# A change to a kernel

A Trainium2 kernel in Tile for eight cores. Each change is traced through the code before it is run; then its result is given, and at the end why.

## The inputs

From the reference program:

~~~python
kernel_name = 'mk_sandwich_d1_jaxref_r8_aa481d'
_drawn_inputs = setup_float32
def setup_float32(seed: int=0):
    np.random.seed(seed)
    _w = jnp.asarray
    def _L0_attn_setup():
        import jax, jax.numpy as jnp
        import numpy as np
        B, N, C = (2, 256, 128)
        H = 16
        D = C // H
        key = jax.random.key(0)
        ks = jax.random.split(key, 5)
        s = 0.02
        return {'x': jax.random.normal(ks[0], (B, N, C), dtype=jnp.float32), 'qkv_w': jax.random.normal(ks[1], (C, 3 * C), dtype=jnp.float32) * s, 'qkv_b': jax.random.normal(ks[2], (3 * C,), dtype=jnp.float32) * s, 'proj_w': jax.random.normal(ks[3], (C, C), dtype=jnp.float32) * s, 'proj_b': jax.random.normal(ks[4], (C,), dtype=jnp.float32) * s}
    _L0_attn_in = _L0_attn_setup()
    def _L0_ffn_setup():
        import jax, jax.numpy as jnp
        import numpy as np
        D_IN, D_HID = (128, 512)
        def _ternary(key, shape):
            return jax.random.randint(key, shape, -1, 2).astype(jnp.float32)
        def _tlin(x, w, s):
            return jnp.einsum('bsi,oi->bso', x, w) * s
        key = jax.random.key(0)
        ks = jax.random.split(key, 12)
        inv = lambda fan: 1.0 / np.sqrt(fan).astype(np.float32)
        return {'x': jax.random.normal(ks[0], (4, 256, D_IN), dtype=jnp.float32), 'w1_w': _ternary(ks[1], (D_HID, D_IN)), 'w1_s': jax.random.uniform(ks[2], (D_HID,), dtype=jnp.float32) * inv(D_IN), 'w2_w': _ternary(ks[3], (D_HID, D_IN)), 'w2_s': jax.random.uniform(ks[4], (D_HID,), dtype=jnp.float32) * inv(D_IN), 'h1_w': _ternary(ks[5], (D_HID, D_HID)), 'h1_s': jax.random.uniform(ks[6], (D_HID,), dtype=jnp.float32) * inv(D_HID), 'h2_w': _ternary(ks[7], (D_HID, D_HID)), 'h2_s': jax.random.uniform(ks[8], (D_HID,), dtype=jnp.float32) * inv(D_HID), 'w3_w': _ternary(ks[9], (D_IN, D_HID)), 'w3_s': jax.random.uniform(ks[10], (D_IN,), dtype=jnp.float32) * inv(D_HID)}
    _L0_ffn_in = _L0_ffn_setup()
    _d = {'L0_attn_x': _L0_attn_in['x'], 'L0_attn_qkv_w': _L0_attn_in['qkv_w'], 'L0_attn_qkv_b': _L0_attn_in['qkv_b'], 'L0_attn_proj_w': _L0_attn_in['proj_w'], 'L0_attn_proj_b': _L0_attn_in['proj_b'], 'L0_ffn_w1_w': _L0_ffn_in['w1_w'], 'L0_ffn_w1_s': _L0_ffn_in['w1_s'], 'L0_ffn_w2_w': _L0_ffn_in['w2_w'], 'L0_ffn_w2_s': _L0_ffn_in['w2_s'], 'L0_ffn_h1_w': _L0_ffn_in['h1_w'], 'L0_ffn_h1_s': _L0_ffn_in['h1_s'], 'L0_ffn_h2_w': _L0_ffn_in['h2_w'], 'L0_ffn_h2_s': _L0_ffn_in['h2_s'], 'L0_ffn_w3_w': _L0_ffn_in['w3_w'], 'L0_ffn_w3_s': _L0_ffn_in['w3_s']}
    _x0 = _d['L0_attn_x']
    _d['L0_attn_x'] = jax.random.normal(jax.random.fold_in(jax.random.key(0), 1), (16, 512, 128), dtype=_x0.dtype)
    del _x0
    return _d
def setup_float32(seed=0):
    import zlib
    import numpy as np
    out = dict(_drawn_inputs(seed))
    spreads = {}
    factors = {}
    for name, (base, spread) in spreads.items():
        noise = np.random.default_rng([zlib.crc32(name.encode()), seed]).standard_normal(out[name].shape)
        drawn = base * np.exp(spread * noise) if base else spread * noise
        out[name] = jnp.asarray(drawn.astype(out[name].dtype))
    for name, factor in factors.items():
        out[name] = (out[name] * factor).astype(out[name].dtype)
    return out
def setup_inputs():
    return {k: jnp.asarray(v).astype(jnp.bfloat16) for k, v in setup_float32(0).items()}
~~~

## The kernel

This version passes the check below.

~~~python
import numpy as np
import concourse.bass as bass
import concourse.tile as tile
from concourse import mybir
from concourse.libnrt import PhysicalAddress
from concourse.replica_groups import get_cc_xor_peer_info
from concourse.libnrt import get_dma_mask_from_physical, logical_to_physical_core_id
from concourse.masks import make_identity
F32 = mybir.dt.float32
BF = mybir.dt.bfloat16
I32 = mybir.dt.int32
AF = mybir.ActivationFunctionType
OP = mybir.AluOpType
ET = mybir.EngineType
AX = mybir.AxisListType
P = 128
C = 128
H = 16
D = 8
EPS = 1e-5
SCALE = float(D) ** -0.5
SAFE = 70.0
UNITS = ((0, 0, (0, 1)), (0, 1, (0, 1)), (1, 0, (0, 1)), (1, 1, (0, 1)))
SB = 3
MB = 1
def input_shard_spec():
    return {"L0_attn_x": (("core_a", "core_b", "hbm"), None, None)}
def kernel(tc, ins, outs):
    nc = tc.nc
    x_in = ins["L0_attn_x"]
    out = outs[0]
    import contextlib
    es = contextlib.ExitStack()
    with es:
        cst = es.enter_context(tc.sbuf_pool(name="cst", bufs=1))
        wk = es.enter_context(tc.sbuf_pool(name="wk", bufs=3))
        ptp = es.enter_context(tc.sbuf_pool(name="ptp", bufs=6))
        ps_s = es.enter_context(tc.psum_pool(name="ps_s", bufs=SB))
        ps_o = es.enter_context(tc.psum_pool(name="ps_o", bufs=1))
        ps_m = es.enter_context(tc.psum_pool(name="ps_m", bufs=MB))
        es.enter_context(tc.manual_schedule(engines={ET.Activation}))
        x_sb = [cst.tile([P, 2, 2, C], BF, name=f"x{b}") for b in range(2)]
        wqkv = cst.tile([P, 384], BF, name="wqkv")
        brow0 = cst.tile([1, 384], BF, name="brow0")
        bvB = cst.tile([P, 128], BF, name="bvB")
        pbB = cst.tile([P, 128], BF, name="pbB")
        projw = cst.tile([P, 128], BF, name="projw")
        qkvb = ins["L0_attn_qkv_b"]
        nc.sync.dma_start(out=x_sb[0][:], in_=x_in[0, :, :].rearrange("(u p t) c -> p u t c", u=2, t=2))
        nc.scalar.dma_start(out=wqkv[:], in_=ins["L0_attn_qkv_w"][:, :])
        nc.scalar.dma_start(out=brow0[:], in_=qkvb[:].unsqueeze(0))
        nc.sync.dma_start(out=x_sb[1][:], in_=x_in[1, :, :].rearrange("(u p t) c -> p u t c", u=2, t=2))
        nc.gpsimd.dma_start(out=bvB[:], in_=qkvb[256:384].unsqueeze(0).broadcast_to([P, 128]))
        nc.gpsimd.dma_start(out=pbB[:], in_=ins["L0_attn_proj_b"][:].unsqueeze(0).broadcast_to([P, 128]))
        wnat = {}
        snat = {}
        for nm, o, i in (("w1", 512, 128), ("w2", 512, 128), ("h1", 512, 512), ("h2", 512, 512), ("w3", 128, 512)):
            oc = o // P
            wnat[nm] = cst.tile([P, oc, i], BF, name=f"wn_{nm}")
            snat[nm] = cst.tile([P, oc], BF, name=f"sn_{nm}")
            nc.sync.dma_start(out=wnat[nm][:], in_=ins[f"L0_ffn_{nm}_w"][:, :].rearrange("(p oc) i -> p oc i", oc=oc))
            nc.sync.dma_start(out=snat[nm][:], in_=ins[f"L0_ffn_{nm}_s"][:].rearrange("(p oc) -> p oc", oc=oc))
            if nm == "w2":
                nc.sync.dma_start(out=projw[:], in_=ins["L0_attn_proj_w"][:, :])
        ident = cst.tile([P, P], BF, name="ident")
        make_identity(nc, ident[:])
        nhalf = cst.tile([P, 4], F32, name="nhalf")
        nc.gpsimd.memset(nhalf[:], -0.5)
        one1 = cst.tile([1, 1], BF, name="one1")
        nc.vector.memset(one1[:], 1.0)
        onec = cst.tile([P, 1], BF, name="onec")
        nc.vector.memset(onec[:], 1.0)
        wqk = cst.tile([P, 2, 4, P], BF, name="wqk")
        nc.vector.memset(wqk[:], 0.0)
        brow = cst.tile([1, 2, 4, P], BF, name="brow")
        nc.vector.memset(brow[:], 0.0)
        nc.vector.memset(brow[:, 1, :, :].rearrange("p j (i e) -> p (j i) e", i=4)[:, :, D:D + 1], 1.0)
        negmax = [cst.tile([P, 4, 512], BF, name=f"negmax{b}") for b in range(2)]
        vaug = [cst.tile([P, 4, H, D + 1], BF, name=f"vaug{b}") for b in range(2)]
        for b in range(2):
            nc.vector.memset(negmax[b][:], 0.0)
            nc.vector.memset(vaug[b][:, :, :, D:D + 1], 1.0)
        def rstd_of(mv, n):
            r = wk.tile([P, n, 1], F32, name="rs")
            ve = wk.tile([P, n, 1], F32, name="ve")
            nc.gpsimd.tensor_scalar(ve[:], mv[:, :, 1:2], EPS, None, op0=OP.add)
            nc.gpsimd.tensor_tensor(r[:], ve[:], nhalf[:, 0:n].unsqueeze(2), op=OP.pow)
            return r
        def stats(srcs):
            n = len(srcs)
            st = wk.tile([P, n, 6], F32, name="st")
            mv = wk.tile([P, n, 2], F32, name="mv")
            for k, s in enumerate(srcs):
                nc.vector.bn_stats(st[:, k, :], s)
            for k in range(n):
                nc.vector.bn_aggr(mv[:, k, :], st[:, k, :])
            return mv, rstd_of(mv, n)
        def layer_norm(b):
            mv, r = stats([x_sb[b][:, u, t, :] for u in range(2) for t in range(2)])
            xn = cst.tile([P, 4, C], BF, name=f"xn{b}")
            for k in range(4):
                eng = nc.gpsimd if k % 2 else nc.vector
                eng.tensor_scalar(xn[:, k, :], x_sb[b][:, k // 2, k % 2, :], mv[:, k, 0:1], r[:, k, :], op0=OP.subtract, op1=OP.mult)
            return xn
        xn = [None, None]
        xn[0] = layer_norm(0)
        for s in range(2):
            nc.scalar.copy(
                wqk[:, s, :, :].rearrange("p j (i e) -> p j i e", i=4)[:, :, :, 0:D],
                wqkv[:, s * 128:(s + 1) * 128].rearrange("p (j i e) -> p j i e", j=4, i=4),
            )
        wsq = cst.tile([P, 256], BF, name="wsq")
        nc.scalar.activation(wsq[:], wqkv[:, 0:256], AF.Square)
        bsq = cst.tile([1, 256], BF, name="bsq")
        nc.scalar.activation(bsq[:], brow0[:, 0:256], AF.Square)
        for s in range(2):
            nc.scalar.copy(
                brow[:, s, :, :].rearrange("p j (i e) -> p j i e", i=4)[:, :, :, 0:D],
                brow0[:, s * 128:(s + 1) * 128].rearrange("p (j i e) -> p j i e", j=4, i=4),
            )
        cps = ps_m.tile([1, 256], F32, name="m")
        nc.tensor.matmul(cps[:], lhsT=onec[:], rhs=wsq[:], start=True, stop=False)
        nc.tensor.matmul(cps[:], lhsT=one1[:], rhs=bsq[:], start=False, stop=True)
        hn = cst.tile([1, 32], F32, name="hn")
        nc.vector.tensor_reduce(hn[:], cps[:].rearrange("p (g e) -> p g e", e=D), axis=AX.X, op=OP.add)
        hp = cst.tile([1, 16], F32, name="hp")
        nc.vector.tensor_tensor(hp[:], hn[:, 0:16], hn[:, 16:32], op=OP.mult)
        hm = cst.tile([1, 1], F32, name="hm")
        nc.vector.reduce_max(hm[:], hp[:], axis=AX.X)
        flag = cst.tile([1, 1], I32, name="flag")
        limit = (SAFE / (129.0 * SCALE)) ** 2
        nc.vector.tensor_scalar(flag[:], hm[:], limit, None, op0=OP.is_gt)
        unsafe = nc.values_load(flag[0:1, 0:1], engines=[ET.PE, ET.DVE], min_val=0, max_val=1)
        bcol = cst.tile([P, 8], F32, name="bcol")
        bps = ps_m.tile([P, 8], F32, name="m")
        for s in range(2):
            for j in range(4):
                nc.tensor.matmul(bps[:, s * 4 + j:s * 4 + j + 1], lhsT=brow[:, s, j, :], rhs=one1[:], start=True, stop=True)
        nc.vector.tensor_copy(bcol[:], bps[:])
        qT = [[cst.tile([P, 512], BF, name=f"qT{b}{j}") for j in range(4)] for b in range(2)]
        kT = [[cst.tile([P, 512], BF, name=f"kT{b}{j}") for j in range(4)] for b in range(2)]
        def transposed(b):
            tp = ps_m.tile([P, 512], BF, name="m")
            for k in range(4):
                nc.tensor.transpose(tp[:, k * P:(k + 1) * P], xn[b][:, k, :], ident[:])
            xnT = wk.tile([P, 512], BF, name="xnT")
            nc.vector.tensor_copy(xnT[:], tp[:])
            return xnT
        def qk(b, j, xnT, kact=False, slow=False):
            pq = ps_s.tile([P, 2, 512], F32, name="s")
            for s in range(2):
                nc.tensor.matmul(pq[:, s, :], lhsT=wqk[:, s, j, :], rhs=xnT[:], start=True, stop=True)
            if slow:
                nc.vector.tensor_scalar(qT[b][j][:], pq[:, 0, :], bcol[:, j:j + 1], None, op0=OP.add)
            else:
                nc.vector.scalar_tensor_tensor(qT[b][j][:], pq[:, 0, :], bcol[:, j:j + 1], negmax[b][:, j, :], op0=OP.add, op1=OP.add)
            if kact:
                nc.scalar.activation(kT[b][j][:], pq[:, 1, :], AF.Identity, bias=bcol[:, 4 + j:5 + j])
            else:
                nc.vector.tensor_scalar(kT[b][j][:], pq[:, 1, :], bcol[:, 4 + j:5 + j], None, op0=OP.add)
        def vproj(b, xnT):
            pv = ps_m.tile([P, 512], F32, name="m")
            for k in range(4):
                nc.tensor.matmul(pv[:, k * P:(k + 1) * P], lhsT=xnT[:, k * P:(k + 1) * P], rhs=wqkv[:, 256:384], start=True, stop=True)
            nc.vector.tensor_tensor(
                vaug[b][:, :, :, 0:D], pv[:].rearrange("p (k h e) -> p k h e", k=4, e=D),
                bvB[:].rearrange("p (h e) -> p h e", e=D).unsqueeze(1).broadcast_to([P, 4, H, D]), op=OP.add)
        def row_max(b):
            with tc.If(unsafe):
                xnT = transposed(b)
                for j in range(4):
                    qk(b, j, xnT, slow=True)
                mx = wk.tile([P, 4, 4, 4], F32, name="mx")
                for j in range(4):
                    for t in range(4):
                        for ip in range(2):
                            ps = ps_s.tile([P, 2, 512], F32, name="s")
                            for k in range(2):
                                i = ip * 2 + k
                                nc.tensor.matmul(ps[:, k, :], lhsT=qT[b][j][32 * i:32 * i + 32, t * P:(t + 1) * P],
                                                 rhs=kT[b][j][32 * i:32 * i + 32, :], start=True, stop=True, tile_position=(32 * i, 0))
                            nc.vector.reduce_max(mx[:, t, j, ip * 2:ip * 2 + 2], ps[:], axis=AX.X)
                for j in range(4):
                    mp = wk.tile([P, 4, P], BF, name="mp")
                    nc.vector.memset(mp[:], 0.0)
                    nc.vector.tensor_scalar(mp[:].rearrange("p t (i e) -> p t i e", i=4)[:, :, :, D], mx[:, :, j, :], -1.0, None, op0=OP.mult)
                    tp = ps_m.tile([P, 512], BF, name="m")
                    for t in range(4):
                        nc.tensor.transpose(tp[:, t * P:(t + 1) * P], mp[:, t, :], ident[:])
                    nc.vector.tensor_copy(negmax[b][:, j, :], tp[:])
        wT = {}
        wS = {}
        def scale_weight(nm, mul=1.0):
            w, s = wnat[nm], snat[nm]
            oc, i = w.shape[1], w.shape[2]
            ws = cst.tile([P, oc, i], BF, name=f"ws_{nm}")
            sf = cst.tile([P, oc], F32, name=f"sf_{nm}")
            nc.gpsimd.tensor_scalar(sf[:], s[:], mul, None, op0=OP.mult)
            for a in range(oc):
                nc.gpsimd.tensor_scalar(ws[:, a, :], w[:, a, :], sf[:, a:a + 1], None, op0=OP.mult)
            wS[nm] = ws
            wT[nm] = cst.tile([P, i // P, oc, P], BF, name=f"wT_{nm}")
        def turn_weight(nm, g):
            ws = wS[nm]
            oc, i = ws.shape[1], ws.shape[2]
            ic = i // P
            blocks = [(k, a) for k in range(ic) for a in range(oc)][g * 4:g * 4 + 4]
            flat = wT[nm][:].rearrange("p k a o -> p (k a o)")
            tp = ps_m.tile([P, 4 * P], BF, name="m")
            for n, (k, a) in enumerate(blocks):
                src = ws[:, a, :].rearrange("p (m c) -> p c m", c=ic)[:, k, :] if ic > 1 else ws[:, a, :]
                nc.tensor.transpose(tp[:, n * P:(n + 1) * P], src, ident[:])
            nc.vector.tensor_copy(flat[:, g * 4 * P:(g * 4 + len(blocks)) * P], tp[:, 0:len(blocks) * P])
        NU = len(UNITS)
        nq = [P * len(ts) for _, _, ts in UNITS]
        po = {}
        groups = []
        for u in range(NU):
            nk = 512 // nq[u]
            for j in range(4):
                for k in range(0, 4, nk):
                    groups.append((u, j, list(range(k, k + nk))))
        first = {u: min(g for g, x in enumerate(groups) if x[0] == u) for u in range(NU)}
        def scores(g):
            u, j, ks = groups[g]
            b, qh, ts = UNITS[u]
            q0 = qh * 256 + ts[0] * P
            n = nq[u]
            ps = [ps_s.tile([P, 2, len(ks), n], F32, name="s") for _ in range(2)]
            for x, kt in enumerate(ks):
                for i in range(4):
                    nc.tensor.matmul(ps[i // 2][:, i % 2, x, :], lhsT=kT[b][j][32 * i:32 * i + 32, kt * P:(kt + 1) * P],
                                     rhs=qT[b][j][32 * i:32 * i + 32, q0:q0 + n],
                                     start=True, stop=True, tile_position=(32 * i, 0))
            pts = []
            for c in range(2):
                pt = ptp.tile([P, 2, len(ks), n], BF, name="pt")
                nc.scalar.activation(pt[:], ps[c][:], AF.Exp, scale=SCALE)
                pts.append(pt)
            return pts
        def av(g, pts):
            u, j, ks = groups[g]
            b, qh, ts = UNITS[u]
            begin = g == first[u]
            if begin:
                po[u] = ps_o.tile([P, len(ts), H, D + 1], F32, name="o")
            for i in range(4):
                for x, kt in enumerate(ks):
                    for t in range(len(ts)):
                        nc.tensor.matmul(po[u][:, t, 4 * j + i, :], lhsT=pts[i // 2][:, i % 2, x, t * P:(t + 1) * P],
                                         rhs=vaug[b][:, kt, 4 * j + i, :],
                                         start=begin, stop=(kt == 3), skip_group_check=True)
                        begin = False
        x1 = [cst.tile([P, len(UNITS[u][2]), C], F32, name=f"x1_{u}") for u in range(NU)]
        xn2T = [cst.tile([P, nq[u]], BF, name=f"xn2T{u}") for u in range(NU)]
        def xpart(u):
            b, qh, ts = UNITS[u]
            return x_sb[b][:, qh, ts[0]:ts[-1] + 1, :]
        def post(u):
            n = len(UNITS[u][2])
            rec = wk.tile([P, n, H, 1], F32, name="rec")
            nc.vector.reciprocal(rec[:], po[u][:, :, :, D:D + 1])
            o_sb = wk.tile([P, n, H, D], BF, name="o_sb")
            nc.vector.tensor_tensor(o_sb[:], po[u][:, :, :, 0:D], rec[:].broadcast_to([P, n, H, D]), op=OP.mult)
            tp = ps_m.tile([P, n * P], BF, name="m")
            for t in range(n):
                nc.tensor.transpose(tp[:, t * P:(t + 1) * P], o_sb[:, t, :, :].rearrange("p h e -> p (h e)"), ident[:])
            oT = wk.tile([P, n * P], BF, name="oT")
            nc.vector.tensor_copy(oT[:], tp[:])
            pp = ps_m.tile([P, n, C], F32, name="m")
            for t in range(n):
                nc.tensor.matmul(pp[:, t, :], lhsT=oT[:, t * P:(t + 1) * P], rhs=projw[:], start=True, stop=True)
            a = wk.tile([P, n, C], F32, name="a")
            nc.vector.tensor_tensor(a[:], pp[:], pbB[:].unsqueeze(1).broadcast_to([P, n, C]), op=OP.add)
            mv, r = stats([a[:, t, :] for t in range(n)])
            for t in range(n):
                nc.vector.tensor_scalar(a[:, t, :], a[:, t, :], mv[:, t, 0:1], r[:, t, :], op0=OP.subtract, op1=OP.mult)
            nc.vector.tensor_tensor(x1[u][:], a[:], xpart(u), op=OP.add)
            mv, r = stats([x1[u][:, t, :] for t in range(n)])
            xn2 = wk.tile([P, n, C], BF, name="xn2")
            for t in range(n):
                nc.vector.tensor_scalar(xn2[:, t, :], x1[u][:, t, :], mv[:, t, 0:1], r[:, t, :], op0=OP.subtract, op1=OP.mult)
            tp = ps_m.tile([P, n * P], BF, name="m")
            for t in range(n):
                nc.tensor.transpose(tp[:, t * P:(t + 1) * P], xn2[:, t, :], ident[:])
            nc.vector.tensor_copy(xn2T[u][:], tp[:])
        def bufs(nm, dt=BF):
            return [cst.tile([P, 4, nq[u]], dt, name=f"{nm}{u}") for u in range(NU)]
        a_sb, th, us, gT, hp1, hp2, h1, h2 = (bufs("a"), bufs("th", F32), bufs("us"), bufs("gT"), bufs("hp1"), bufs("hp2"), bufs("h1"), bufs("h2"))
        yo = [cst.tile([P, len(UNITS[u][2]), C], BF, name=f"yo{u}") for u in range(NU)]
        def layer(w, u, src, lo=0, hi=4):
            ic = wT[w].shape[1]
            if (hi - lo) * nq[u] > 512:
                ps = ps_s.tile([P, hi - lo, nq[u]], F32, name="s")
            else:
                ps = ps_m.tile([P, hi - lo, nq[u]], F32, name="m")
            for o in range(lo, hi):
                for i in range(ic):
                    nc.tensor.matmul(ps[:, o - lo, :], lhsT=wT[w][:, i, o, :], rhs=src(i), start=(i == 0), stop=(i == ic - 1))
            return ps
        def ffn_w1(u, direct=False):
            ps = layer("w1", u, lambda i: xn2T[u][:])
            if direct:
                for h in range(2):
                    sl = slice(2 * h, 2 * h + 2)
                    nc.scalar.activation(th[u][:, sl, :], ps[:, sl, :], AF.Tanh, scale=0.5)
                    nc.vector.scalar_tensor_tensor(us[u][:, sl, :], th[u][:, sl, :], 1.0, ps[:, sl, :], op0=OP.add, op1=OP.mult)
            else:
                nc.vector.tensor_copy(a_sb[u][:], ps[:])
        def tanh(u):
            nc.scalar.activation(th[u][:], a_sb[u][:], AF.Tanh, scale=0.5)
        def ffn_w2(u, direct=False):
            if not direct:
                nc.vector.scalar_tensor_tensor(us[u][:], th[u][:], 1.0, a_sb[u][:], op0=OP.add, op1=OP.mult)
            ps = layer("w2", u, lambda i: xn2T[u][:])
            for h in range(2):
                sl = slice(2 * h, 2 * h + 2)
                nc.vector.tensor_tensor(gT[u][:, sl, :], ps[:, sl, :], us[u][:, sl, :], op=OP.mult)
        def ffn_h(u, n, h, direct=False):
            w, src, pre, dst = (("h1", gT, hp1, h1), ("h2", h1, hp2, h2))[n - 1]
            if direct:
                if h:
                    return
                ps = layer(w, u, lambda i: src[u][:, i, :])
                for h in range(2):
                    sl = slice(2 * h, 2 * h + 2)
                    nc.scalar.activation(dst[u][:, sl, :], ps[:, sl, :], AF.Gelu)
            else:
                sl = slice(2 * h, 2 * h + 2)
                ps = layer(w, u, lambda i: src[u][:, i, :], 2 * h, 2 * h + 2)
                nc.vector.tensor_copy(pre[u][:, sl, :], ps[:])
        def gelu(u, n):
            pre, dst = ((hp1, h1), (hp2, h2))[n - 1]
            nc.scalar.activation(dst[u][:], pre[u][:], AF.Gelu)
        def ffn_out(u):
            n = len(UNITS[u][2])
            py = ps_m.tile([P, n, C], F32, name="m")
            for t in range(n):
                for i in range(4):
                    nc.tensor.matmul(py[:, t, :], lhsT=h2[u][:, i, t * P:(t + 1) * P], rhs=wT["w3"][:, i, 0, :], start=(i == 0), stop=(i == 3))
            mv, r = stats([py[:, t, :] for t in range(n)])
            y = wk.tile([P, n, C], F32, name="y")
            for t in range(n):
                nc.vector.tensor_scalar(y[:, t, :], py[:, t, :], mv[:, t, 0:1], r[:, t, :], op0=OP.subtract, op1=OP.mult)
            nc.vector.tensor_tensor(yo[u][:], y[:], x1[u][:], op=OP.add)
        gath = [cst.tile([P, 8, len(UNITS[u][2]), C], BF, name=f"gath{u}") for u in range(NU)]
        out_v = out.rearrange("(r b) (q p t) c -> p r b q t c", b=2, q=2, t=2)
        cch = []
        def open_cc():
            for u in range(NU):
                nc.gpsimd.memset(gath[u][:], 0.0)
            cch.append(es.enter_context(tc.collective(replica_groups=[list(range(8))], shared_outs=[g[:] for g in gath], sems=NU)))
        def send(u):
            b, qh, ts = UNITS[u]
            cc = cch[0]
            sem = cc.sems[u]
            for arm in tc.SwitchCoreId([ET.Pool], n=128):
                rank = arm.logical % 8
                root = arm.logical - rank
                rp = PhysicalAddress.from_phys(logical_to_physical_core_id(root, arm.node_id_4), node_id=arm.node_id_4)
                if rank == 0:
                    cc.wait_entry_barrier(synchronizes=[gath[u][:]])
                    nc.gpsimd.tensor_copy(gath[u][:, 0, :, :], yo[u][:])
                    tot = 0
                    for r in range(1, 8):
                        sp = logical_to_physical_core_id(root + r, arm.node_id_4)
                        tot += bin(get_dma_mask_from_physical(sp, rp.phys)).count("1")
                    cc.wait_inc(sem, tot, acquire=[gath[u][:]])
                else:
                    mask = get_dma_mask_from_physical(arm.pa.phys, rp.phys)
                    cc.remote_dma(gath[u][:, rank, :, :], yo[u][:], remote_sem=sem, pid=rp.pnc, routing_id=rp.rid, dma_engine_mask=mask)
            nc.sync.dma_start(out=out_v[:, :, b, qh, ts[0]:ts[-1] + 1, :], in_=gath[u][:])
        row_max(0)
        xnT0 = transposed(0)
        qk(0, 0, xnT0, kact=True)
        vproj(0, xnT0)
        for j in range(1, 4):
            qk(0, j, xnT0)
        hooks = {}
        def hook(g, *fs):
            hooks.setdefault(g, []).extend(fs)
        xnTs = {}
        def qkv1a():
            xn[1] = layer_norm(1)
        def qkv1b():
            row_max(1)
            xnTs[1] = transposed(1)
        hook(0, lambda: scale_weight("w1"), lambda: scale_weight("w2", 0.5))
        hook(1, qkv1a)
        hook(2, qkv1b, open_cc)
        hook(3, lambda: qk(1, 0, xnTs[1]), lambda: scale_weight("h1"))
        hook(4, lambda: vproj(1, xnTs[1]), lambda: qk(1, 1, xnTs[1]))
        hook(5, lambda: turn_weight("w1", 0), lambda: turn_weight("w2", 0))
        hook(6, lambda: turn_weight("h1", 0), lambda: turn_weight("h1", 1), lambda: scale_weight("h2"))
        hook(7, lambda: turn_weight("h1", 2), lambda: turn_weight("h1", 3), lambda: scale_weight("w3"))
        hook(10, lambda: qk(1, 2, xnTs[1]))
        hook(11, lambda: qk(1, 3, xnTs[1]))
        hook(14, lambda: turn_weight("h2", 0), lambda: turn_weight("h2", 1))
        hook(16, lambda: turn_weight("h2", 2), lambda: turn_weight("h2", 3))
        hook(18, lambda: turn_weight("w3", 0))
        for u in range(3):
            s = 8 * u
            hook(s + 8, lambda u=u: post(u))
            hook(s + 12, lambda u=u: ffn_w1(u))
            hook(s + 15, lambda u=u: tanh(u), lambda u=u: ffn_w2(u))
            hook(s + 17, lambda u=u: ffn_h(u, 1, 0))
            hook(s + 18, lambda u=u: ffn_h(u, 1, 1))
        hook(28, lambda: gelu(0, 1), lambda: gelu(1, 1))
        for u in range(2):
            for h in range(2):
                hook(28 + 2 * u + h, lambda u=u, h=h: ffn_h(u, 2, h))
        prev = None
        n = len(groups)
        for g in range(n):
            pts = scores(g)
            if prev is not None:
                av(g - 1, prev)
            prev = pts
            for f in hooks.get(g, []):
                f()
        av(n - 1, prev)
        post(3)
        for k in sorted(hooks):
            if k >= n:
                for f in hooks[k]:
                    f()
        ffn_w1(3, direct=True)
        ffn_w2(3, direct=True)
        gelu(0, 2)
        gelu(1, 2)
        gelu(2, 1)
        for h in range(2):
            ffn_h(2, 2, h, direct=True)
        for u in range(2):
            ffn_out(u)
        for h in range(2):
            ffn_h(3, 1, h, direct=True)
        ffn_out(2)
        for h in range(2):
            ffn_h(3, 2, h, direct=True)
        for u in range(3):
            send(u)
        ffn_out(3)
        send(3)
~~~

## The check

Each version is built for the chip and then run in the instruction-level simulator with its race detector on. The run must end, and the outputs must be finite and agree with the reference within bounds. A version can fail by a data race, a semaphore race, a deadlock, NaN or inf, wrong values, a read of memory that it has not written, or a refusal by the build. The simulator fills memory that was never written with NaN and refuses most reads of bytes that still belong to an earlier tile. Tile gives a tile its slot at its first write; tiles of one tag take their slots in the order in which the code first writes them, while other ready work may be reordered; a deadlock over slots is found when the kernel is built. The race detector takes semaphore waits and drains, with what follows from them, as order. Queue order serves between TensorE's matmuls and transposes, except in the row-tile case below; on another engine it does not order a compute instruction's write after an earlier compute instruction's read, whatever the distance. It also counts as data races, when nothing orders them, two engines on one PSUM bank and 32-partition quadrant, reads included; two matmuls from different row tiles of one tiling mode into one bank and quadrant; and two Pool instructions in which different Q7 cores both read or both write the same 16 partitions, the cores being counted from each operand's start partition. A wait on an engine's compute instruction covers its earlier compute instructions. Most reads of SBUF or PSUM bytes last written under another tensor's name are refused, padding included.

## Change 1, to the kernel above

~~~diff
--- before.py
+++ after.py
@@ -21,8 +21,7 @@
 SCALE = float(D) ** -0.5
 SAFE = 70.0
 UNITS = ((0, 0, (0, 1)), (0, 1, (0, 1)), (1, 0, (0, 1)), (1, 1, (0, 1)))
-SB = 3
-MB = 1
+BUDGET = 900
 def input_shard_spec():
     return {"L0_attn_x": (("core_a", "core_b", "hbm"), None, None)}
 def kernel(tc, ins, outs):
@@ -34,11 +33,10 @@
     with es:
         cst = es.enter_context(tc.sbuf_pool(name="cst", bufs=1))
         wk = es.enter_context(tc.sbuf_pool(name="wk", bufs=3))
-        ptp = es.enter_context(tc.sbuf_pool(name="ptp", bufs=6))
-        ps_s = es.enter_context(tc.psum_pool(name="ps_s", bufs=SB))
-        ps_o = es.enter_context(tc.psum_pool(name="ps_o", bufs=1))
-        ps_m = es.enter_context(tc.psum_pool(name="ps_m", bufs=MB))
-        es.enter_context(tc.manual_schedule(engines={ET.Activation}))
+        ptp = es.enter_context(tc.sbuf_pool(name="ptp", bufs=8))
+        ps_s = es.enter_context(tc.psum_pool(name="ps_s", bufs=3))
+        ps_m = es.enter_context(tc.psum_pool(name="ps_m", bufs=2))
+        es.enter_context(tc.manual_schedule(engines={ET.Activation, ET.PE}))
         x_sb = [cst.tile([P, 2, 2, C], BF, name=f"x{b}") for b in range(2)]
         wqkv = cst.tile([P, 384], BF, name="wqkv")
         brow0 = cst.tile([1, 384], BF, name="brow0")
@@ -48,10 +46,10 @@
         qkvb = ins["L0_attn_qkv_b"]
         nc.sync.dma_start(out=x_sb[0][:], in_=x_in[0, :, :].rearrange("(u p t) c -> p u t c", u=2, t=2))
         nc.scalar.dma_start(out=wqkv[:], in_=ins["L0_attn_qkv_w"][:, :])
-        nc.scalar.dma_start(out=brow0[:], in_=qkvb[:].unsqueeze(0))
+        nc.sync.dma_start(out=brow0[:], in_=qkvb[:].unsqueeze(0))
         nc.sync.dma_start(out=x_sb[1][:], in_=x_in[1, :, :].rearrange("(u p t) c -> p u t c", u=2, t=2))
-        nc.gpsimd.dma_start(out=bvB[:], in_=qkvb[256:384].unsqueeze(0).broadcast_to([P, 128]))
-        nc.gpsimd.dma_start(out=pbB[:], in_=ins["L0_attn_proj_b"][:].unsqueeze(0).broadcast_to([P, 128]))
+        nc.sync.dma_start(out=bvB[:], in_=qkvb[256:384].unsqueeze(0).broadcast_to([P, 128]))
+        nc.sync.dma_start(out=pbB[:], in_=ins["L0_attn_proj_b"][:].unsqueeze(0).broadcast_to([P, 128]))
         wnat = {}
         snat = {}
         for nm, o, i in (("w1", 512, 128), ("w2", 512, 128), ("h1", 512, 512), ("h2", 512, 512), ("w3", 128, 512)):
@@ -68,6 +66,8 @@
         nc.gpsimd.memset(nhalf[:], -0.5)
         one1 = cst.tile([1, 1], BF, name="one1")
         nc.vector.memset(one1[:], 1.0)
+        warm = cst.tile([1, 1], F32, name="warm")
+        nc.scalar.activation(warm[:], one1[:], AF.Exp)
         onec = cst.tile([P, 1], BF, name="onec")
         nc.vector.memset(onec[:], 1.0)
         wqk = cst.tile([P, 2, 4, P], BF, name="wqk")
@@ -78,7 +78,7 @@
         negmax = [cst.tile([P, 4, 512], BF, name=f"negmax{b}") for b in range(2)]
         vaug = [cst.tile([P, 4, H, D + 1], BF, name=f"vaug{b}") for b in range(2)]
         for b in range(2):
-            nc.vector.memset(negmax[b][:], 0.0)
+            nc.gpsimd.memset(negmax[b][:].rearrange("p j q -> p (j q)").bitcast(F32), 0.0)
             nc.vector.memset(vaug[b][:, :, :, D:D + 1], 1.0)
         def rstd_of(mv, n):
             r = wk.tile([P, n, 1], F32, name="rs")
@@ -99,20 +99,19 @@
             mv, r = stats([x_sb[b][:, u, t, :] for u in range(2) for t in range(2)])
             xn = cst.tile([P, 4, C], BF, name=f"xn{b}")
             for k in range(4):
-                eng = nc.gpsimd if k % 2 else nc.vector
-                eng.tensor_scalar(xn[:, k, :], x_sb[b][:, k // 2, k % 2, :], mv[:, k, 0:1], r[:, k, :], op0=OP.subtract, op1=OP.mult)
+                nc.vector.tensor_scalar(xn[:, k, :], x_sb[b][:, k // 2, k % 2, :], mv[:, k, 0:1], r[:, k, :], op0=OP.subtract, op1=OP.mult)
             return xn
         xn = [None, None]
         xn[0] = layer_norm(0)
+        wsq = cst.tile([P, 256], BF, name="wsq")
+        nc.scalar.activation(wsq[:], wqkv[:, 0:256], AF.Square)
+        bsq = cst.tile([1, 256], BF, name="bsq")
+        nc.scalar.activation(bsq[:], brow0[:, 0:256], AF.Square)
         for s in range(2):
             nc.scalar.copy(
                 wqk[:, s, :, :].rearrange("p j (i e) -> p j i e", i=4)[:, :, :, 0:D],
                 wqkv[:, s * 128:(s + 1) * 128].rearrange("p (j i e) -> p j i e", j=4, i=4),
             )
-        wsq = cst.tile([P, 256], BF, name="wsq")
-        nc.scalar.activation(wsq[:], wqkv[:, 0:256], AF.Square)
-        bsq = cst.tile([1, 256], BF, name="bsq")
-        nc.scalar.activation(bsq[:], brow0[:, 0:256], AF.Square)
         for s in range(2):
             nc.scalar.copy(
                 brow[:, s, :, :].rearrange("p j (i e) -> p j i e", i=4)[:, :, :, 0:D],
@@ -146,18 +145,17 @@
             xnT = wk.tile([P, 512], BF, name="xnT")
             nc.vector.tensor_copy(xnT[:], tp[:])
             return xnT
-        def qk(b, j, xnT, kact=False, slow=False):
-            pq = ps_s.tile([P, 2, 512], F32, name="s")
-            for s in range(2):
-                nc.tensor.matmul(pq[:, s, :], lhsT=wqk[:, s, j, :], rhs=xnT[:], start=True, stop=True)
-            if slow:
-                nc.vector.tensor_scalar(qT[b][j][:], pq[:, 0, :], bcol[:, j:j + 1], None, op0=OP.add)
+        def qk(b, j, which, xnT, act=False, slow=False):
+            ps = ps_m.tile([P, 512], F32, name="m")
+            nc.tensor.matmul(ps[:], lhsT=wqk[:, which, j, :], rhs=xnT[:], start=True, stop=True)
+            bias = bcol[:, which * 4 + j:which * 4 + j + 1]
+            dst = (qT, kT)[which][b][j]
+            if act:
+                nc.scalar.activation(dst[:], ps[:], AF.Identity, bias=bias)
+            elif which == 0 and not slow:
+                nc.vector.scalar_tensor_tensor(dst[:], ps[:], bias, negmax[b][:, j, :], op0=OP.add, op1=OP.add)
             else:
-                nc.vector.scalar_tensor_tensor(qT[b][j][:], pq[:, 0, :], bcol[:, j:j + 1], negmax[b][:, j, :], op0=OP.add, op1=OP.add)
-            if kact:
-                nc.scalar.activation(kT[b][j][:], pq[:, 1, :], AF.Identity, bias=bcol[:, 4 + j:5 + j])
-            else:
-                nc.vector.tensor_scalar(kT[b][j][:], pq[:, 1, :], bcol[:, 4 + j:5 + j], None, op0=OP.add)
+                nc.vector.tensor_scalar(dst[:], ps[:], bias, None, op0=OP.add)
         def vproj(b, xnT):
             pv = ps_m.tile([P, 512], F32, name="m")
             for k in range(4):
@@ -169,7 +167,8 @@
             with tc.If(unsafe):
                 xnT = transposed(b)
                 for j in range(4):
-                    qk(b, j, xnT, slow=True)
+                    qk(b, j, 0, xnT, slow=True)
+                    qk(b, j, 1, xnT, slow=True)
                 mx = wk.tile([P, 4, 4, 4], F32, name="mx")
                 for j in range(4):
                     for t in range(4):
@@ -220,7 +219,6 @@
             for j in range(4):
                 for k in range(0, 4, nk):
                     groups.append((u, j, list(range(k, k + nk))))
-        first = {u: min(g for g, x in enumerate(groups) if x[0] == u) for u in range(NU)}
         def scores(g):
             u, j, ks = groups[g]
             b, qh, ts = UNITS[u]
@@ -238,38 +236,43 @@
                 nc.scalar.activation(pt[:], ps[c][:], AF.Exp, scale=SCALE)
                 pts.append(pt)
             return pts
-        def av(g, pts):
-            u, j, ks = groups[g]
+        o_sb = [cst.tile([P, len(UNITS[u][2]), H, D], BF, name=f"o_sb{u}") for u in range(NU)]
+        def av(u, j, parts):
             b, qh, ts = UNITS[u]
-            begin = g == first[u]
-            if begin:
-                po[u] = ps_o.tile([P, len(ts), H, D + 1], F32, name="o")
-            for i in range(4):
-                for x, kt in enumerate(ks):
-                    for t in range(len(ts)):
-                        nc.tensor.matmul(po[u][:, t, 4 * j + i, :], lhsT=pts[i // 2][:, i % 2, x, t * P:(t + 1) * P],
-                                         rhs=vaug[b][:, kt, 4 * j + i, :],
-                                         start=begin, stop=(kt == 3), skip_group_check=True)
-                        begin = False
+            n = len(ts)
+            po = ps_m.tile([P, n, 4, D + 1], F32, name="m")
+            begin = True
+            for ks, pts in parts:
+                for i in range(4):
+                    for x, kt in enumerate(ks):
+                        for t in range(n):
+                            nc.tensor.matmul(po[:, t, i, :], lhsT=pts[i // 2][:, i % 2, x, t * P:(t + 1) * P],
+                                             rhs=vaug[b][:, kt, 4 * j + i, :],
+                                             start=begin, stop=(kt == 3), skip_group_check=True)
+                            begin = False
+            rec = wk.tile([P, n, 4, 1], F32, name="rec")
+            nc.vector.reciprocal(rec[:], po[:, :, :, D:D + 1])
+            nc.vector.tensor_tensor(o_sb[u][:, :, 4 * j:4 * j + 4, :], po[:, :, :, 0:D], rec[:].broadcast_to([P, n, 4, D]), op=OP.mult)
         x1 = [cst.tile([P, len(UNITS[u][2]), C], F32, name=f"x1_{u}") for u in range(NU)]
         xn2T = [cst.tile([P, nq[u]], BF, name=f"xn2T{u}") for u in range(NU)]
         def xpart(u):
             b, qh, ts = UNITS[u]
             return x_sb[b][:, qh, ts[0]:ts[-1] + 1, :]
-        def post(u):
+        oT = [cst.tile([P, nq[u]], BF, name=f"oT{u}") for u in range(NU)]
+        xn2 = [cst.tile([P, len(UNITS[u][2]), C], BF, name=f"xn2_{u}") for u in range(NU)]
+        def post_turn(u, src, dst):
             n = len(UNITS[u][2])
-            rec = wk.tile([P, n, H, 1], F32, name="rec")
-            nc.vector.reciprocal(rec[:], po[u][:, :, :, D:D + 1])
-            o_sb = wk.tile([P, n, H, D], BF, name="o_sb")
-            nc.vector.tensor_tensor(o_sb[:], po[u][:, :, :, 0:D], rec[:].broadcast_to([P, n, H, D]), op=OP.mult)
             tp = ps_m.tile([P, n * P], BF, name="m")
             for t in range(n):
-                nc.tensor.transpose(tp[:, t * P:(t + 1) * P], o_sb[:, t, :, :].rearrange("p h e -> p (h e)"), ident[:])
-            oT = wk.tile([P, n * P], BF, name="oT")
-            nc.vector.tensor_copy(oT[:], tp[:])
+                nc.tensor.transpose(tp[:, t * P:(t + 1) * P], src(t), ident[:])
+            nc.vector.tensor_copy(dst[:], tp[:])
+        def post1(u):
+            post_turn(u, lambda t: o_sb[u][:, t, :, :].rearrange("p h e -> p (h e)"), oT[u])
+        def post2(u):
+            n = len(UNITS[u][2])
             pp = ps_m.tile([P, n, C], F32, name="m")
             for t in range(n):
-                nc.tensor.matmul(pp[:, t, :], lhsT=oT[:, t * P:(t + 1) * P], rhs=projw[:], start=True, stop=True)
+                nc.tensor.matmul(pp[:, t, :], lhsT=oT[u][:, t * P:(t + 1) * P], rhs=projw[:], start=True, stop=True)
             a = wk.tile([P, n, C], F32, name="a")
             nc.vector.tensor_tensor(a[:], pp[:], pbB[:].unsqueeze(1).broadcast_to([P, n, C]), op=OP.add)
             mv, r = stats([a[:, t, :] for t in range(n)])
@@ -277,61 +280,54 @@
                 nc.vector.tensor_scalar(a[:, t, :], a[:, t, :], mv[:, t, 0:1], r[:, t, :], op0=OP.subtract, op1=OP.mult)
             nc.vector.tensor_tensor(x1[u][:], a[:], xpart(u), op=OP.add)
             mv, r = stats([x1[u][:, t, :] for t in range(n)])
-            xn2 = wk.tile([P, n, C], BF, name="xn2")
-            for t in range(n):
-                nc.vector.tensor_scalar(xn2[:, t, :], x1[u][:, t, :], mv[:, t, 0:1], r[:, t, :], op0=OP.subtract, op1=OP.mult)
-            tp = ps_m.tile([P, n * P], BF, name="m")
-            for t in range(n):
-                nc.tensor.transpose(tp[:, t * P:(t + 1) * P], xn2[:, t, :], ident[:])
-            nc.vector.tensor_copy(xn2T[u][:], tp[:])
+            for t in range(n):
+                nc.vector.tensor_scalar(xn2[u][:, t, :], x1[u][:, t, :], mv[:, t, 0:1], r[:, t, :], op0=OP.subtract, op1=OP.mult)
+        def post3(u):
+            post_turn(u, lambda t: xn2[u][:, t, :], xn2T[u])
         def bufs(nm, dt=BF):
             return [cst.tile([P, 4, nq[u]], dt, name=f"{nm}{u}") for u in range(NU)]
-        a_sb, th, us, gT, hp1, hp2, h1, h2 = (bufs("a"), bufs("th", F32), bufs("us"), bufs("gT"), bufs("hp1"), bufs("hp2"), bufs("h1"), bufs("h2"))
+        a_sb, th, us, gT, hp1, h1, h2 = (bufs("a"), bufs("th", F32), bufs("us"), bufs("gT"), bufs("hp1"), bufs("h1"), bufs("h2"))
         yo = [cst.tile([P, len(UNITS[u][2]), C], BF, name=f"yo{u}") for u in range(NU)]
-        def layer(w, u, src, lo=0, hi=4):
+        def rows(u):
+            w = min(4, 512 // nq[u])
+            return [slice(o, o + w) for o in range(0, 4, w)]
+        def layer(w, u, src, sl, pool=None):
             ic = wT[w].shape[1]
-            if (hi - lo) * nq[u] > 512:
-                ps = ps_s.tile([P, hi - lo, nq[u]], F32, name="s")
+            n = sl.stop - sl.start
+            if pool is ps_s:
+                ps = ps_s.tile([P, n, nq[u]], F32, name="s")
             else:
-                ps = ps_m.tile([P, hi - lo, nq[u]], F32, name="m")
-            for o in range(lo, hi):
+                ps = ps_m.tile([P, n, nq[u]], F32, name="m")
+            for o in range(sl.start, sl.stop):
                 for i in range(ic):
-                    nc.tensor.matmul(ps[:, o - lo, :], lhsT=wT[w][:, i, o, :], rhs=src(i), start=(i == 0), stop=(i == ic - 1))
+                    nc.tensor.matmul(ps[:, o - sl.start, :], lhsT=wT[w][:, i, o, :], rhs=src(i), start=(i == 0), stop=(i == ic - 1))
             return ps
-        def ffn_w1(u, direct=False):
-            ps = layer("w1", u, lambda i: xn2T[u][:])
-            if direct:
-                for h in range(2):
-                    sl = slice(2 * h, 2 * h + 2)
-                    nc.scalar.activation(th[u][:, sl, :], ps[:, sl, :], AF.Tanh, scale=0.5)
-                    nc.vector.scalar_tensor_tensor(us[u][:, sl, :], th[u][:, sl, :], 1.0, ps[:, sl, :], op0=OP.add, op1=OP.mult)
-            else:
-                nc.vector.tensor_copy(a_sb[u][:], ps[:])
+        def ffn_w1(u, sl):
+            ps = layer("w1", u, lambda i: xn2T[u][:], sl)
+            nc.vector.tensor_copy(a_sb[u][:, sl, :], ps[:])
         def tanh(u):
             nc.scalar.activation(th[u][:], a_sb[u][:], AF.Tanh, scale=0.5)
-        def ffn_w2(u, direct=False):
-            if not direct:
-                nc.vector.scalar_tensor_tensor(us[u][:], th[u][:], 1.0, a_sb[u][:], op0=OP.add, op1=OP.mult)
-            ps = layer("w2", u, lambda i: xn2T[u][:])
-            for h in range(2):
-                sl = slice(2 * h, 2 * h + 2)
-                nc.vector.tensor_tensor(gT[u][:, sl, :], ps[:, sl, :], us[u][:, sl, :], op=OP.mult)
-        def ffn_h(u, n, h, direct=False):
-            w, src, pre, dst = (("h1", gT, hp1, h1), ("h2", h1, hp2, h2))[n - 1]
-            if direct:
-                if h:
-                    return
-                ps = layer(w, u, lambda i: src[u][:, i, :])
-                for h in range(2):
-                    sl = slice(2 * h, 2 * h + 2)
-                    nc.scalar.activation(dst[u][:, sl, :], ps[:, sl, :], AF.Gelu)
-            else:
-                sl = slice(2 * h, 2 * h + 2)
-                ps = layer(w, u, lambda i: src[u][:, i, :], 2 * h, 2 * h + 2)
-                nc.vector.tensor_copy(pre[u][:, sl, :], ps[:])
-        def gelu(u, n):
-            pre, dst = ((hp1, h1), (hp2, h2))[n - 1]
-            nc.scalar.activation(dst[u][:], pre[u][:], AF.Gelu)
+            nc.vector.scalar_tensor_tensor(us[u][:], th[u][:], 1.0, a_sb[u][:], op0=OP.add, op1=OP.mult)
+        def ffn_w1_direct(u):
+            ps = layer("w1", u, lambda i: xn2T[u][:], slice(0, 4), ps_s)
+            for sl in rows(u):
+                nc.scalar.activation(th[u][:, sl, :], ps[:, sl, :], AF.Tanh, scale=0.5)
+                nc.vector.scalar_tensor_tensor(us[u][:, sl, :], th[u][:, sl, :], 1.0, ps[:, sl, :], op0=OP.add, op1=OP.mult)
+        def ffn_w2(u, sl, pool=None):
+            ps = layer("w2", u, lambda i: xn2T[u][:], sl, pool)
+            for r in rows(u):
+                if r.start >= sl.start and r.stop <= sl.stop:
+                    nc.vector.tensor_tensor(gT[u][:, r, :], ps[:, r.start - sl.start:r.stop - sl.start, :], us[u][:, r, :], op=OP.mult)
+        def ffn_h1(u, sl):
+            ps = layer("h1", u, lambda i: gT[u][:, i, :], sl)
+            nc.vector.tensor_copy(hp1[u][:, sl, :], ps[:])
+        def gelu1(u):
+            nc.scalar.activation(h1[u][:], hp1[u][:], AF.Gelu)
+        def ffn_h_direct(u, n):
+            w, src, dst = (("h1", gT, h1), ("h2", h1, h2))[n - 1]
+            ps = layer(w, u, lambda i: src[u][:, i, :], slice(0, 4), ps_s)
+            for sl in rows(u):
+                nc.scalar.activation(dst[u][:, sl, :], ps[:, sl, :], AF.Gelu)
         def ffn_out(u):
             n = len(UNITS[u][2])
             py = ps_m.tile([P, n, C], F32, name="m")
@@ -347,8 +343,6 @@
         out_v = out.rearrange("(r b) (q p t) c -> p r b q t c", b=2, q=2, t=2)
         cch = []
         def open_cc():
-            for u in range(NU):
-                nc.gpsimd.memset(gath[u][:], 0.0)
             cch.append(es.enter_context(tc.collective(replica_groups=[list(range(8))], shared_outs=[g[:] for g in gath], sems=NU)))
         def send(u):
             b, qh, ts = UNITS[u]
@@ -370,75 +364,99 @@
                     mask = get_dma_mask_from_physical(arm.pa.phys, rp.phys)
                     cc.remote_dma(gath[u][:, rank, :, :], yo[u][:], remote_sem=sem, pid=rp.pnc, routing_id=rp.rid, dma_engine_mask=mask)
             nc.sync.dma_start(out=out_v[:, :, b, qh, ts[0]:ts[-1] + 1, :], in_=gath[u][:])
+        n = len(groups)
+        end = [max(g for g in range(n) if groups[g][0] == u) for u in range(NU)]
+        fills = []
+        acts = {}
+        def fill(g, cols, f):
+            fills.append((g, len(fills), cols, f))
+        def pump(g):
+            left[0] = min(left[0], 0) + BUDGET
+            fills.sort(key=lambda x: x[:2])
+            while fills and fills[0][0] <= g and left[0] > 0:
+                _, _, cols, f = fills.pop(0)
+                left[0] -= cols
+                f()
+        left = [0]
         row_max(0)
         xnT0 = transposed(0)
-        qk(0, 0, xnT0, kact=True)
-        vproj(0, xnT0)
-        for j in range(1, 4):
-            qk(0, j, xnT0)
-        hooks = {}
-        def hook(g, *fs):
-            hooks.setdefault(g, []).extend(fs)
+        qk(0, 0, 0, xnT0)
+        qk(0, 0, 1, xnT0, act=True)
         xnTs = {}
-        def qkv1a():
+        def ln1():
             xn[1] = layer_norm(1)
-        def qkv1b():
+            scale_weight("w1")
+            scale_weight("w2", 0.5)
+            scale_weight("h1")
+            scale_weight("h2")
+            scale_weight("w3")
+        def start1():
             row_max(1)
             xnTs[1] = transposed(1)
-        hook(0, lambda: scale_weight("w1"), lambda: scale_weight("w2", 0.5))
-        hook(1, qkv1a)
-        hook(2, qkv1b, open_cc)
-        hook(3, lambda: qk(1, 0, xnTs[1]), lambda: scale_weight("h1"))
-        hook(4, lambda: vproj(1, xnTs[1]), lambda: qk(1, 1, xnTs[1]))
-        hook(5, lambda: turn_weight("w1", 0), lambda: turn_weight("w2", 0))
-        hook(6, lambda: turn_weight("h1", 0), lambda: turn_weight("h1", 1), lambda: scale_weight("h2"))
-        hook(7, lambda: turn_weight("h1", 2), lambda: turn_weight("h1", 3), lambda: scale_weight("w3"))
-        hook(10, lambda: qk(1, 2, xnTs[1]))
-        hook(11, lambda: qk(1, 3, xnTs[1]))
-        hook(14, lambda: turn_weight("h2", 0), lambda: turn_weight("h2", 1))
-        hook(16, lambda: turn_weight("h2", 2), lambda: turn_weight("h2", 3))
-        hook(18, lambda: turn_weight("w3", 0))
-        for u in range(3):
-            s = 8 * u
-            hook(s + 8, lambda u=u: post(u))
-            hook(s + 12, lambda u=u: ffn_w1(u))
-            hook(s + 15, lambda u=u: tanh(u), lambda u=u: ffn_w2(u))
-            hook(s + 17, lambda u=u: ffn_h(u, 1, 0))
-            hook(s + 18, lambda u=u: ffn_h(u, 1, 1))
-        hook(28, lambda: gelu(0, 1), lambda: gelu(1, 1))
-        for u in range(2):
-            for h in range(2):
-                hook(28 + 2 * u + h, lambda u=u, h=h: ffn_h(u, 2, h))
-        prev = None
-        n = len(groups)
+            open_cc()
+        fill(0, 512, lambda: qk(0, 1, 0, xnT0))
+        fill(0, 512, lambda: qk(0, 1, 1, xnT0))
+        fill(0, 0, ln1)
+        fill(0, 512, lambda: vproj(0, xnT0))
+        for j in (2, 3):
+            for w in range(2):
+                fill(j - 1, 512, lambda j=j, w=w: qk(0, j, w, xnT0))
+        fill(4, 512, start1)
+        fill(5, 512, lambda: vproj(1, xnTs[1]))
+        for j in range(4):
+            for w in range(2):
+                fill(5 + 2 * j, 512, lambda j=j, w=w: qk(1, j, w, xnTs[1]))
+        for k, (nm, g) in enumerate([("w1", 0), ("w2", 0)] + [("h1", g) for g in range(4)] + [("h2", g) for g in range(4)] + [("w3", 0)]):
+            fill(8 + k if k < 6 else 14 + k, 512, lambda nm=nm, g=g: turn_weight(nm, g))
+        for u in range(NU - 1):
+            e = end[u]
+            fill(e + 1, 256, lambda u=u: post1(u))
+            fill(e + 2, 256, lambda u=u: post2(u))
+            fill(e + 6, 256, lambda u=u: post3(u))
+            if u == NU - 2:
+                continue
+            for h, sl in enumerate(rows(u)):
+                fill(e + 7, 512, lambda u=u, sl=sl: ffn_w1(u, sl))
+            acts.setdefault(e + 9, []).append(lambda u=u: tanh(u))
+            for sl in rows(u):
+                fill(e + 11, 512, lambda u=u, sl=sl: ffn_w2(u, sl))
+            for h, sl in enumerate(rows(u)):
+                fill(e + 12 + h, 2048, lambda u=u, sl=sl: ffn_h1(u, sl))
+        parts = []
+        pend = scores(0)
         for g in range(n):
-            pts = scores(g)
-            if prev is not None:
-                av(g - 1, prev)
-            prev = pts
-            for f in hooks.get(g, []):
+            u, j, ks = groups[g]
+            parts.append((ks, pend))
+            if g + 1 < n:
+                pend = scores(g + 1)
+            for f in acts.get(g, []):
                 f()
-        av(n - 1, prev)
-        post(3)
-        for k in sorted(hooks):
-            if k >= n:
-                for f in hooks[k]:
-                    f()
-        ffn_w1(3, direct=True)
-        ffn_w2(3, direct=True)
-        gelu(0, 2)
-        gelu(1, 2)
-        gelu(2, 1)
-        for h in range(2):
-            ffn_h(2, 2, h, direct=True)
-        for u in range(2):
+            if g + 1 == n or groups[g + 1][:2] != (u, j):
+                av(u, j, parts)
+                parts = []
+            pump(g)
+        m, z = NU - 2, NU - 1
+        for _, _, _, f in fills:
+            f()
+        ffn_w1_direct(m)
+        post1(z)
+        ffn_w2(m, slice(0, 4), ps_s)
+        post2(z)
+        for u in range(m):
+            gelu1(u)
+        for u in range(m):
+            ffn_h_direct(u, 2)
+        ffn_h_direct(m, 1)
+        for u in range(m):
             ffn_out(u)
-        for h in range(2):
-            ffn_h(3, 1, h, direct=True)
-        ffn_out(2)
-        for h in range(2):
-            ffn_h(3, 2, h, direct=True)
-        for u in range(3):
+        post3(z)
+        ffn_w1_direct(z)
+        ffn_h_direct(m, 2)
+        ffn_w2(z, slice(0, 4), ps_s)
+        ffn_h_direct(z, 1)
+        ffn_out(m)
+        ffn_h_direct(z, 2)
+        for u in range(z):
             send(u)
-        ffn_out(3)
-        send(3)
+        ffn_out(z)
+        send(z)
~~~

### Trace

1. The hunks, in order.
 - Constants: `SB`/`MB` go and `BUDGET = 900` arrives. Pools: `ptp` has 8 slots, `ps_s` 3, `ps_m` 2, and `ps_o` is gone. `ET.PE` joins the manual schedule.
 - `brow0`, `bvB` and `pbB` are loaded from the sync queue.
 - A `warm` Exp is added on the scalar engine. `negmax` is cleared on Pool through an F32 bitcast.
 - `layer_norm` is all vector, and the Square activations move before the copies.
 - `qk` is split by `which` into one 512-column `ps_m` tile per call.
 - `av(u, j, parts)` takes a `ps_m` tile per head group and divides into `o_sb[u]`.
 - `post` becomes `post1`/`post2`/`post3`, with per-unit `oT` and `xn2`.
 - `layer` and `ffn_w2` take a slice and a pool, `ffn_w1` and `ffn_h1` a slice. `hp2` is gone.
 - `open_cc` loses the `gath` memsets.
 - Hooks become `fills`, drained by `pump` under a column budget, plus `acts` at fixed groups. The tail is reordered.

2. PSUM space. A `ps_s` tile `[P, 2, 512]` F32 is 4 KiB, two banks, so 3 slots make 6 banks. The largest `ps_m` tile is 512 F32, one bank, so 2 slots make 2. The `po` tile is 2·4·9·4 = 288 bytes. The sum is 8 banks, which is what PSUM holds. `ffn_w1_direct` uses `[P, 4, 256]` F32 = 4 KiB in `ps_s`, which matches. Space closes.

3. The accumulation bits in the new `av`. `start=begin` is true only for the first matmul of a tile. The Trainium skill's PSUM page says that such a matmul clears the written bits of the whole bank in its quadrants, and that later matmuls without it overwrite where the bit is clear and add where it is set. The tile owns its bank, and each (t, i) column block gets kt 0..3 once. The arithmetic is sound, provided that `pts` and `vaug` hold data.

4. Small operands. `warm` reads `one1`, written by the vector memset just before it. The `negmax` bitcast covers 2048 BF elements as 1024 F32 words of zero, the same bytes. Pool touches only SBUF there. In `qk`, `bias` is column `which*4+j` of `bcol`, where the bias matmuls put it. These close.

5. The groups. Each unit has nq = 256, so nk = 512 // 256 = 2. Each (u, j) gives two groups, 32 in all: g 0,1 are (0,0), g 2,3 are (0,1), and g 8 starts unit 1. `av(u, j, parts)` runs at odd g, before `pump(g)`.

6. Who writes `vaug[0]` before the first `av`? The old code called `vproj(0, xnT0)` before the loop. Now it is `fill(0, 512, lambda: vproj(0, xnT0))`, fourth in the list after two `qk` fills of 512 and `ln1` of 0.

 `pump(0)`: `left[0] = min(0, 0) + 900` = 900. The first `qk(0, 1, 0)` leaves 388. Since 388 > 0, `qk(0, 1, 1)` runs and leaves -124. The condition `left[0] > 0` now fails, so even the zero-cost `ln1` is not popped, and neither is `vproj(0)`.

 At g = 1: `pend = scores(2)`, whose `qT`/`kT[0][1]` exist. Then `groups[2][:2]` is (0,1), not (0,0), so `av(0, 0, parts)` is issued. Only after that does `pump(1)` run, with -124 + 900 = 776: `ln1`, then `vproj(0)`.

 The matmul in that `av` has `rhs=vaug[b][:, kt, 4 * j + i, :]`, all 9 columns. The only earlier write is `nc.vector.memset(vaug[b][:, :, :, D:D + 1], 1.0)`, column 8. Columns 0..7 have no writer yet.

7. Could scheduling put `vproj(0)` ahead of that read? Its write of `vaug[0]` follows the read in program order, so the tracked dependency is write-after-read and holds the write back. PE is also under manual order. The tile is in `cst` under its own name, with no earlier contents. So the read meets never-written bytes on every core and every schedule.

8. Score operands in later trips. `pump(1)`: `vproj(0)` leaves 264 and `qk(0,2,0)` leaves -248. `pump(2)`: 652, `qk(0,2,1)` leaves 140, `qk(0,3,0)` leaves -372. `scores(4)` at g = 3 has both j = 2 operands. `pump(3)`: 528, `qk(0,3,1)` leaves 16, before `scores(6)` at g = 5. For image 1, `qk(1,3,1)` comes out in `pump(12)`, while `scores(16)` is at g = 15. These close; the `vproj(1)` fill is popped at g = 5, well ahead of its `av` at g = 17.

9. Do the fixed `acts` follow their fills? For unit 0, e = 7: the second `ffn_w1(0)` slice is popped by `pump(15)`, and `tanh(0)` is at g = 16, so that closes. For unit 1, e = 15: `ffn_w1(1)` has key 22 and `tanh(1)` is at g = 24.
 - `pump(18)` pops the two `ffn_w2(0)` slices: -124.
 - `pump(19)`: 776, the first `ffn_h1(0)` slice costs 2048: -1272.
 - `pump(20)`: -372, nothing.
 - `pump(21)`: 528, `turn_weight("h2", 0)` leaves 16, and the second `ffn_h1(0)` slice leaves -2032.
 - `pump(22)`: -1132. `pump(23)`: -232. Nothing is popped.

 At g = 24 `tanh(1)` reads `a_sb[1]` before either `ffn_w1(1)` slice has been issued. That is a second read of a tile with no writer, here one with no write at all.

10. The removed `gath` memsets. On ranks 1..7 `send` writes only to the root's memory, yet every core issues `nc.sync.dma_start(out=..., in_=gath[u][:])`. The removed memset was the only printed local write of those bytes there. Whether `tc.collective` with `shared_outs` counts as a write is not printed, so this stays a third suspicion of the same kind and is not needed for the verdict.

11. Weighing. No space or operand fault appeared. The first fault met in program order is the `vaug[0]` read at g = 1, certain on every schedule. `tanh(1)` on the unwritten `a_sb[1]` follows; it could be noticed while the kernel is built, but it is still a read before any write. NaN would be the consequence of the fill pattern; the cause is an unwritten read. The forecast is failure by a read of memory never written, with NaN on the way as the nearest other label.

Verdict before the run: it reads memory that it has not written, or goes out of bounds (chance of passing: 3 in 100).

### Result

The version read memory that it had not written, or went out of bounds.

~~~text
concourse.bass_interp.WorkerFailure: Worker process crashed during simulation: 1 (exit code 1), 2 (exit code 1), 3 (exit code 1), 4 (exit code 1), 5 (exit code 1), 6 (exit code 1), 7 (exit code 1), 8 (exit code 1)
Worker 1 raised RuntimeError: Attempt to read data for sbuf tensor vaug0_165 (id: 32) accessed memory that's partially uninitialized
(The other workers' errors are in this exception's `raised`, and on stderr.)
~~~

## Trying a fix

Step 6 found it: Worker 1's vaug0_165 is vaug[0], columns 0..7 of which only vproj(0) writes, so that call must precede the loop. Steps 9 and 10 name kindred slips: tanh(1) must queue behind both ffn_w1(1) slices, and gath needs its removed memsets.

~~~diff
--- before.py
+++ after.py
@@ -344,4 +344,6 @@
         cch = []
         def open_cc():
+            for u in range(NU):
+                nc.gpsimd.memset(gath[u][:], 0.0)
             cch.append(es.enter_context(tc.collective(replica_groups=[list(range(8))], shared_outs=[g[:] for g in gath], sems=NU)))
         def send(u):
@@ -383,4 +385,5 @@
         qk(0, 0, 0, xnT0)
         qk(0, 0, 1, xnT0, act=True)
+        vproj(0, xnT0)
         xnTs = {}
         def ln1():
@@ -398,5 +401,4 @@
         fill(0, 512, lambda: qk(0, 1, 1, xnT0))
         fill(0, 0, ln1)
-        fill(0, 512, lambda: vproj(0, xnT0))
         for j in (2, 3):
             for w in range(2):
@@ -418,5 +420,5 @@
             for h, sl in enumerate(rows(u)):
                 fill(e + 7, 512, lambda u=u, sl=sl: ffn_w1(u, sl))
-            acts.setdefault(e + 9, []).append(lambda u=u: tanh(u))
+            fill(e + 9, 0, lambda u=u: tanh(u))
             for sl in rows(u):
                 fill(e + 11, 512, lambda u=u, sl=sl: ffn_w2(u, sl))
~~~

vproj(0) now precedes every av, and both qk(0, 1) fills still come out in pump(0), before scores(2). Sorted keys keep ffn_w1, tanh, ffn_w2 in that order; by count tanh(1) comes out in pump(27). Only post3(2) is left for the tail. No PSUM or SBUF tile is added. The remaining risk is a race that the early stop hid, or a slot deadlock that the patch's new order brings under the manual PE order; it looks modest. Chance of passing: 80 in 100.

The patched version passed the check.

The run bears out the patch as a whole: `vproj(0, xnT0)` before the loop cures the order that the first run refused. The `tanh` fill and the restored `gath` memsets were not run alone, so the run proves neither needed; for `tanh` the need rests on the count in step 9. V's projection for image 0 leaves the budgeted queue, and the removal of the memsets is taken back. The patched version was not run on a chip.

## Why change 1 failed

The deciding rule is the check's: no read of memory that the program has not written. Before the change, straight-line code protected these lines, since `vproj(0, xnT0)` stood ahead of the loop and so of every `av`. After the change, only the ones memset had written `vaug[0]` by the first `av`: 64 of 576 elements per partition. The other 512, columns 0..7, were still to come from `vproj(0)`.

The fault is not the simulator's alone: the code places the V write after its use, so on a chip these matmuls would multiply whatever those SBUF bytes then held.

The trace in hindsight. The forecast of failure was right. Step 6 decided it, by running `pump(0)` with 900 and placing `av` before `pump(1)`; step 7 rightly kept the scheduler from reversing them. Step 1 is loose in saying that `layer_norm` is all vector: its normalising instructions are, but `rstd_of`, reached through `stats`, still runs on Pool.

The recount of steps 8 and 9 agrees, down to -2032 at `pump(21)` and `ffn_w1(1)` not issued when `tanh(1)` comes at g = 24. No run shows that second fault alone; the patched version removes it by giving `tanh` a key between those of `ffn_w1` and `ffn_w2`.

Step 10 rested on what `tc.collective` does, which is not printed. The patched version restores the memsets, so its pass leaves that question open. Step 11's doubt about the build is settled: the failing version reached simulation.

To carry over. When straight-line producers move into a queue drained under a budget, run the budget by hand up to each consumer that stays at a fixed place. Check that the producer has been popped before it, including any fixed action queued by group number.
